# A change to a kernel

A Trainium2 kernel in raw Bass. Each change is traced through the code before it is run; then its result is given, and at the end why.

## The inputs

From the reference program:

~~~python
kernel_name = 'mk_decoder_postln_d1_seqx_r2_6d5044'
~~~

The reference program's inputs, by name, type and shape:

~~~text
x: float32 [8, 512, 512]
ctx_1024: float32 [8, 512, 512]
mask_BxS2_bk0: bool [8, 512]
L0_attn_qkv_w: float32 [512, 1536]
L0_attn_qkv_b: float32 [1536]
L0_attn_out_w: float32 [512, 512]
L0_attn_out_b: float32 [512]
L0_attn_norm1_w: float32 [512]
L0_attn_norm2_w: float32 [512]
L0_attn_mlp_w1: float32 [512, 2048]
L0_attn_mlp_b1: float32 [2048]
L0_attn_mlp_w2: float32 [2048, 512]
L0_attn_mlp_b2: float32 [512]
L0_xattn_ln_x_g: float32 [512]
L0_xattn_ln_x_b: float32 [512]
L0_xattn_ln_l_g: float32 [512]
L0_xattn_ln_l_b: float32 [512]
L0_xattn_q_gamma: float32 [64]
L0_xattn_k_gamma: float32 [64]
L0_xattn_W_q: float32 [512, 512]
L0_xattn_W_kv: float32 [512, 1024]
L0_xattn_W_out: float32 [512, 512]
L0_xattn_b_out: float32 [512]
L0_ffn_w_int8: int32 [512, 512]
L0_ffn_weight_scale: float32 []
L0_ffn_bias: float32 [512]
~~~

## The kernel

This version passes the check below. Parts that the changes do not touch are left out, as marked.

~~~python
from contextlib import ExitStack
import concourse.bass as bass
from concourse import mybir
F32 = mybir.dt.float32
F32R = mybir.dt.float32r
BF16 = mybir.dt.bfloat16
I32 = mybir.dt.int32
ACT = mybir.ActivationFunctionType
ALU = mybir.AluOpType
AX = mybir.AxisListType.X
P = 128
B, L, E = 8, 512, 512
TT = L // P
FT = E // P
H1, D1 = 16, 32
CH = P // D1
NC = H1 // CH
FF = 4 * E
GT = FF // P
H2, D2 = 8, 64
KV = 2 * L
KT = KV // P
SC = L + (L - P) + (L - 2 * P) + (L - 3 * P)
ROUND = 1.5 * 2 ** 23
def plan_banks(fills, before):
    per_turn = fills_of([bank for _, bank in fills])
    at, seen = {}, [0] * 8
    for name, bank in fills:
        at[name] = (bank, seen[bank])
        seen[bank] += 1
    def bank_of(name):
        return at[name][0]
    def count(name, i):
        bank, n = at[name]
        return before[bank] + i * per_turn[bank] + n + 1
    def count_first(bank, i):
        return before[bank] + i * per_turn[bank] + 1
    after = [before[k] + B * per_turn[k] for k in range(8)]
    return bank_of, count, count_first, after
def fills_of(banks):
    banks = list(banks)
    return [banks.count(k) for k in range(8)]
def plus(a, b):
    return [p + q for p, q in zip(a, b)]
def rows(dram, i):
    return dram[bass.ds(i * L, L), :].rearrange("(t p) e -> p t e", p=P)
def per_partition(vec):
    return vec.rearrange("(f p) -> p f", p=P)
def on_all_partitions(vec):
    return vec.rearrange("(a e) -> a e", a=1).to_broadcast([P, vec.shape[0]])
def layer_norm(sb, sem, tag, tiles, eps=1e-5):
# ... lines 52 to 54 left out
    rstd = sb(f"{tag}_rstd", [P, tiles])
    minus_half = sb(f"{tag}_minus_half", [P, tiles])
    stats_ready = sem(f"{tag}_stats_ready")
    aggr_ready = sem(f"{tag}_mean_var_ready")
    var_ready = sem(f"{tag}_var_eps_ready")
    rstd_ready = sem(f"{tag}_rstd_ready")
    preset = sem(f"{tag}_exponent_set")
    def measure(dve, x, t, i):
        dve.bn_stats(stats[:, t, :], x).then_inc(stats_ready, 1)
    def aggregate(dve, i):
        dve.wait_ge(stats_ready, i * tiles + tiles)
        dve.tensor_copy(var[:, :], stats[:, :, 1])
        for t in range(tiles):
            dve.bn_aggr(mean_var[:, t, :], stats[:, t, :]).then_inc(aggr_ready, 1)
        dve.wait_ge(aggr_ready, i * tiles + tiles)
        dve.tensor_scalar(var[:, :], mean_var[:, :, 1], eps, None, ALU.add).then_inc(var_ready, 1)
    def prepare(pool):
        pool.memset(minus_half[:, :], -0.5).then_inc(preset, 1)
        pool.wait_ge(preset, 1)
    def power(pool, i):
        pool.wait_ge(var_ready, i + 1)
        pool.tensor_tensor(rstd[:, :], var[:, :], minus_half[:, :], ALU.pow).then_inc(rstd_ready, 1)
    def apply(dve, out, x, t, i):
        if t == 0:
            dve.wait_ge(rstd_ready, i + 1)
        return dve.tensor_scalar(out, x, mean_var[:, t, 0:1], rstd[:, t:t + 1], ALU.subtract, ALU.mult)
    return {"measure": measure, "aggregate": aggregate, "prepare": prepare, "power": power, "apply": apply}
def three_products(pe, out, lhs, rhs, first, last):
    (lh, ll), (rh, rl) = lhs, rhs
    pe.matmul(out, ll, rh, start=first, stop=False)
# ... lines 85 to 110 stand in the diff
        b_qk = sb("b_qk", [P, 2 * FT])
        b_v = sb("b_v", [P, E])
# ... lines 113 to 345 stand in the diff
    LAG = 2
    SW = 1024
    fills = [(f"g{g}", 4 + g % 4) for g in range(GT)] + [(f"x{f}", 4 + f) for f in range(FT)]
    fills += [(f"y{t}", t) for t in range(TT)]
    full, free, start = banks
    bank_of, count, count_first, after = plan_banks(fills, plus(start, fills_of(4 + f for f in range(FT))))
    with ExitStack() as ctx:
        def sb(name, shape, dt=F32):
            return ctx.enter_context(nc.sbuf_tensor("m_" + name, shape, dt))
        bank = [ctx.enter_context(nc.psum_tensor(f"m_bank{k}", [P, 512], F32)) for k in range(8)]
        w1_h = sb("w1_h", [P, FT, FF], F32R)
        w1_l = sb("w1_l", [P, FT, FF], F32R)
        w2_h = sb("w2_h", [P, GT, E], F32R)
        w2_l = sb("w2_l", [P, GT, E], F32R)
        ident = sb("ident", [P, P])
        w_norm = sb("w_norm", [P, FT])
        b1 = sb("b1", [P, GT])
        b2 = sb("b2", [P, E])
        minus_half = sb("minus_half", [P, TT])
        H = sb("H", [P, TT, E])
        R = sb("R", [P, TT, E])
        HS = sb("HS", [P, TT, E])
        squares = sb("squares", [P, E])
        ss = sb("ss", [P, TT])
        ms = sb("ms", [P, TT])
        rstd = sb("rstd", [P, TT])
        xT_h = sb("xT_h", [P, FT, L], F32R)
        xT_l = sb("xT_l", [P, FT, L], F32R)
        g_f = sb("g_f", [P, RING, L])
        g_h = sb("g_h", [P, RING, L], F32R)
        g_l = sb("g_l", [P, RING, L], F32R)
        stage = R[:, :, :].rearrange("p t e -> p (t e)").rearrange("p (s n) -> p s n", s=2)
        norm = layer_norm(sb, sem, "m_norm", TT)
        loaded = sem("m_constants_loaded")
        preset = sem("m_exponent_set")
        w_loaded = [sem(f"m_weights_loaded{s}") for s in range(2)]
        w_rounded = sem("m_weights_high_ready")
        w_split = sem("m_weights_split")
        h_loaded = sem("m_h_loaded")
        x_loaded = sem("m_x_loaded")
# ... lines 386 to 389 left out
        xh_ready = sem("m_xT_high_ready")
        rh_ready = sem("m_residual_plus_h")
        rb_ready = sem("m_residual_ready")
# ... lines 393 to 399 left out
        pieces = []
        for k in range(FT):
            for s in range(FF // SW):
                c = slice(s * SW, (s + 1) * SW)
                pieces.append((mlp_w1[k * P:(k + 1) * P, c], w1_h[:, k, c], w1_l[:, k, c]))
        for k in range(0, GT, SW // E):
            src = mlp_w2[k * P:(k + SW // E) * P, :].rearrange("(k p) n -> p k n", p=P)
            pieces.append((src, w2_h[:, k:k + SW // E, :], w2_l[:, k:k + SW // E, :]))
        def staged(s, like):
            flat = stage[:, s % 2, :]
            return flat if len(like.shape) == 2 else flat.rearrange("p (k n) -> p k n", n=E)
        @block.sync
        def _(sp):
            for dst, src in ((ident[:, :], ident_d), (w_norm[:, :], per_partition(norm2_w)),
                             (b1[:, :], per_partition(mlp_b1)), (b2[:, :], on_all_partitions(mlp_b2))):
                sp.dma_start(dst, src, allow_slow_non_contiguous=True).then_inc(loaded, 16)
            sp.dma_start(H[:, :, :], rows(h_d, 0)).then_inc(h_loaded, 16)
            for s, (src, hi, _) in enumerate(pieces):
                if s >= 2:
                    sp.wait_ge(w_split, s - 1)
                sp.dma_start(staged(s, hi), src).then_inc(w_loaded[s % 2], 16)
            sp.wait_ge(w_split, len(pieces))
            sp.sem_inc(x1_stored, 1)
            with sp.Fori(0, B) as i:
                sp.wait_ge(x1_stored, i * 16 + 1)
                sp.dma_start(R[:, :, :], rows(x, i)).then_inc(x_loaded, 16)
                sp.wait_ge(hs_ready, i * TT + TT)
                sp.wait_ge(rh_ready, i * TT + TT)
                sp.dma_start(H[:, :, :], rows(h_d, (i + 1) % B)).then_inc(h_loaded, 16)
                sp.wait_ge(x1_ready, i * TT + TT)
                sp.dma_start(rows(x1_d, i), R[:, :, :]).then_inc(x1_stored, 16)
# ... lines 431 to 433 left out
        def _(pool):
            pool.memset(minus_half[:, :], -0.5).then_inc(preset, 1)
            norm["prepare"](pool)
            pool.wait_ge(preset, 1)
            pool.wait_ge(loaded, 16 * 4)
            def invert(i):
                pool.wait_ge(ms_ready, i + 1)
                pool.tensor_tensor(rstd[:, :], ms[:, :], minus_half[:, :], ALU.pow).then_inc(rstd_ready, 1)
            def low(g, i):
                pool.wait_ge(gh_ready, i * GT + g + 1)
                pool.tensor_tensor(g_l[:, g % RING, :], g_f[:, g % RING, :], g_h[:, g % RING, :].bitcast(F32),
                                   ALU.subtract).then_inc(gl_ready, 1)
            invert(0)
            with pool.Fori(0, B) as i:
                for g in range(GT):
                    low(g, i)
                    if g == 3:
                        pool.wait_ge(x_loaded, i * 16 + 16)
                        for t in range(TT):
                            pool.tensor_tensor(R[:, t, :], R[:, t, :], H[:, t, :], ALU.add).then_inc(rh_ready, 1)
                    if g == 4:
                        pool.wait_ge(rh_ready, i * TT + TT)
                        for t in range(TT):
                            pool.tensor_tensor(R[:, t, :], R[:, t, :], b2[:, :], ALU.add).then_inc(rb_ready, 1)
                    if g == 10:
                        invert(i + 1)
                norm["power"](pool, i)
        @block.scalar
        def _(act):
            act.wait_ge(loaded, 16 * 4)
            def square(i):
                act.wait_ge(h_loaded, i * 16 + 16)
                for t in range(TT):
                    if t:
                        act.wait_ge(ss_ready, i * TT + t)
                    act.activation(squares[:, :], H[:, t, :], ACT.Square, accum_out=ss[:, t:t + 1]).then_inc(ss_ready, 1)
            def evacuate(f, bank_full, count, i):
                act.wait_ge(bank_full, count)
                act.activation(xT_h[:, f, :], bank[4 + f][:, :], ACT.Copy, scale=w_norm[:, f:f + 1]).then_inc(xh_ready, 1)
            for s, (_, hi, _) in enumerate(pieces):
                act.wait_ge(w_loaded[s % 2], 16 * (s // 2 + 1))
                act.activation(hi, staged(s, hi), ACT.Copy).then_inc(w_rounded, 1)
            square(0)
            for f in range(FT):
                evacuate(f, full[4 + f], start[4 + f] + 1, 0)
            with act.Fori(0, B) as i:
                for g in range(GT):
# ... lines 481 to 484 left out
                    act.activation(g_f[:, g % RING, :], bank[bank_of(n)][:, :], ACT.Gelu_apprx_tanh, bias=b1[:, g:g + 1])\
                       .then_inc(free[bank_of(n)], 1)
                    if g == 6:
                        square(i + 1)
# ... lines 489 to 492 left out
        def _(dve):
            for s, (_, hi, lo) in enumerate(pieces):
                dve.wait_ge(w_rounded, s + 1)
                dve.tensor_tensor(lo, staged(s, hi), hi.bitcast(F32), ALU.subtract).then_inc(w_split, 1)
            dve.wait_ge(loaded, 16 * 4)
            def scale(i):
                dve.wait_ge(ss_ready, i * TT + TT)
                dve.tensor_scalar(ms[:, :], ss[:, :], 1.0 / E, 1e-6, ALU.mult, ALU.add).then_inc(ms_ready, 1)
                dve.wait_ge(rstd_ready, i + 1)
                for t in range(TT):
                    dve.tensor_scalar(HS[:, t, :], H[:, t, :], rstd[:, t:t + 1], None, ALU.mult).then_inc(hs_ready, 1)
            def evacuate_low(f, i):
                dve.wait_ge(xh_ready, i * FT + f + 1)
                dve.scalar_tensor_tensor(out=xT_l[:, f, :], in0=bank[4 + f][:, :], scalar=w_norm[:, f:f + 1],
                                         in1=xT_h[:, f, :].bitcast(F32), op0=ALU.mult, op1=ALU.subtract)\
# ... lines 508 to 511 left out
            with dve.Fori(0, B) as i:
# ... lines 513 to 521 left out
                dve.wait_ge(rb_ready, i * TT + TT)
# ... lines 523 to 532 left out
                for t in range(TT):
                    norm["apply"](dve, R[:, t, :], R[:, t, :], t, i).then_inc(x1_ready, 1)
        @block.tensor
        def _(pe):
            pe.wait_ge(loaded, 16 * 4)
            def transposes(f, i, bank_free):
                pe.wait_ge(free[4 + f], bank_free)
                pe.wait_ge(hs_ready, i * TT + TT)
                for t in range(TT):
                    ins = pe.transpose(bank[4 + f][:, t * P:(t + 1) * P], HS[:, t, f * P:(f + 1) * P], ident[:, :])
# ... lines 543 to 546 left out
            with pe.Fori(0, B) as i:
                def up(g):
# ... lines 549 to 555 left out
                    for f in range(FT):
                        ins = three_products(pe, out[:, :], (w1_h[:, f, c], w1_l[:, f, c]), (xT_h[:, f, :], xT_l[:, f, :]),
                                             f == 0, f == FT - 1)
                    ins.then_inc(full[bank_of(n)], 1)
                def down(g):
                    pe.wait_ge(gl_ready, i * GT + g + 1)
                    for t in range(TT):
# ... lines 563 to 566 left out
                        ins = three_products(pe, bank[bank_of(n)][:, :], (g_h[:, g % RING, c], g_l[:, g % RING, c]),
# ... lines 568 to 582 left out
def projection_phase(nc, sem, banks, x1_d, ctx_d, a, ident_d, q_d, k_d, v_d):
    N = 3 * TT
    W = H2 * D2
    SW = 1024
    turned = [(f"l{f}", f) for f in range(FT)] + [(f"c{f}", 4 + f) for f in range(FT)]
    fills = [(f"r{n}", n % 4) for n in range(N)] + [(f"v{n}", 4 + n % 4) for n in range(KT)]
    fills += turned + [(f"rT{j}", j % 8) for j in range(N)]
    full, free, start = banks
    bank_of, count, _, after = plan_banks(fills, plus(start, fills_of(range(8))))
    with ExitStack() as ctx:
        def sb(name, shape, dt=F32):
            return ctx.enter_context(nc.sbuf_tensor("p_" + name, shape, dt))
        bank = [ctx.enter_context(nc.psum_tensor(f"p_bank{k}", [P, 512], F32)) for k in range(8)]
# ... lines 596 to 599 left out
        ident = sb("ident", [P, P])
# ... lines 601 to 603 left out
        minus_half = sb("minus_half", [P, N * H2])
        XL = sb("XL", [P, TT, E])
        XC = sb("XC", [P, TT, E])
# ... lines 607 to 609 left out
        cT_h = sb("cT_h", [P, FT, L], F32R)
        cT_l = sb("cT_l", [P, FT, L], F32R)
        R = sb("R", [P, N, W])
        ssq = sb("ssq", [P, N, H2])
        rms = sb("rms", [P, N, H2])
        qT_h = sb("qT_h", [P, FT, L], F32R)
        qT_l = sb("qT_l", [P, FT, L], F32R)
        kT_h = sb("kT_h", [P, FT, KV], F32R)
        kT_l = sb("kT_l", [P, FT, KV], F32R)
        V = sb("V", [P, KT, H2, 2, D2], F32R)
        stage = R[:, 0:4, :].rearrange("p n w -> p (n w)").rearrange("p (s n) -> p s n", s=2)
        sq = t_f
        norm = layer_norm(sb, sem, "p_norm", 2 * TT)
        loaded = sem("p_constants_loaded")
        preset = sem("p_exponent_set")
        prepared = sem("p_gamma_scaled")
        w_loaded = [sem(f"p_weights_loaded{s}") for s in range(2)]
        w_rounded = sem("p_weights_high_ready")
        w_split = sem("p_weights_split")
        x_loaded = sem("p_x1_loaded")
# ... lines 630 to 635 left out
        rb_ready = sem("p_head_mean_square_ready")
        rms_ready = sem("p_head_rms_inverted")
        rn_ready = sem("p_rows_normalized")
        vh_ready = sem("p_values_high_ready")
# ... lines 640 to 643 left out
        consts = [(ident[:, :], ident_d),
# ... lines 645 to 649 left out
        pieces = []
        for k in range(FT):
            pieces.append((a['L0_xattn_W_kv'][k * P:(k + 1) * P, :], wkv_h[:, k, :], wkv_l[:, k, :]))
        for k in range(0, FT, SW // W):
            src = a['L0_xattn_W_q'][k * P:(k + SW // W) * P, :].rearrange("(k p) n -> p k n", p=P)
            pieces.append((src, wq_h[:, k:k + SW // W, :], wq_l[:, k:k + SW // W, :]))
        def staged(s, like):
            flat = stage[:, s % 2, :]
            return flat if len(like.shape) == 2 else flat.rearrange("p (k n) -> p k n", n=W)
# ... lines 659 to 793 left out
                def value_low(n):
                    b = f"v{n}"
                    dve.wait_ge(vh_ready, i * KT + n + 1)
                    dve.tensor_tensor(V[:, n, :, 1, :], bank[bank_of(b)][:, :].rearrange("p (h d) -> p h d", h=H2),
                                      V[:, n, :, 0, :].bitcast(F32), ALU.subtract).then_inc(free[bank_of(b)], 1)
# ... lines 799 to 868 left out
def cross_phase(nc, sem, banks, x1_d, mask_d, a, ident_d, q_d, k_d, v_d, out_d):
    RING = 4
# ... lines 871 to 882 left out
        order = [("s", 0, t) for t in range(TT)] if opening else []
# ... lines 884 to 896 left out
        fills, ring = [], 0
        for what, m, k in order:
# ... lines 899 to 904 left out
    full, free, start = banks
# ... lines 906 to 913 left out
        bank_of, count, _, _ = plan_banks(fills, before)
# ... lines 915 to 929 left out
    with ExitStack() as ctx:
        def sb(name, shape, dt=F32):
            return ctx.enter_context(nc.sbuf_tensor("c_" + name, shape, dt))
        ps = ctx.enter_context(nc.psum_tensor("c_ps", [P, 8, 512], F32))
        bank = [ps[:, k, :] for k in range(8)]
        wo_h = sb("wo_h", [P, FT, E], F32R)
        wo_l = sb("wo_l", [P, FT, E], F32R)
        w_out = sb("w_out", [P, FT, E])
        w_ffn = sb("w_ffn", [P, 3, FT, E], BF16)
        ident = sb("ident", [P, P])
        b_out = sb("b_out", [P, E])
# ... lines 941 to 945 left out
        minus_half = sb("minus_half", [P, TT])
# ... lines 947 to 950 left out
        pT_h = sb("pT_h", [P, RING, L], F32R)
        pT_l = sb("pT_l", [P, RING, L], F32R)
# ... lines 953 to 956 left out
        XB = sb("XB", [P, TT, E])
        XN = sb("XN", [P, TT, E])
# ... lines 959 to 969 left out
        loaded = sem("c_constants_loaded")
        preset = sem("c_pool_constants_set")
# ... lines 972 to 983 left out
        ph_ready = sem("c_pT_high_ready")
# ... lines 985 to 990 left out
        xb_ready = sem("c_x1_with_bias_ready")
# ... lines 992 to 995 left out
        xs_ready = sem("c_x2_scaled")
# ... lines 997 to 1003 left out
        consts = [(ident[:, :], ident_d),
                  (w_out[:, :, :], a['L0_xattn_W_out'].rearrange("(f p) n -> p f n", p=P)),
                  (b_out[:, :], on_all_partitions(a['L0_xattn_b_out'])), (b_ffn[:, :], on_all_partitions(a['L0_ffn_bias'])),
                  (w_scale[:, :], a['L0_ffn_weight_scale'].rearrange("(a e) -> a e", a=1).to_broadcast([P, 1])),
                  (w_int.bitcast(I32), a['L0_ffn_w_int8'].rearrange("(o p) d -> p o d", p=P)),
                  (mask_u8[:, :, :], mask_d.rearrange("(a b) l -> a b l", a=1))]
# ... lines 1010 to 1165 left out
                def invert(m, k):
                    n, at = f"s{m}.{k}", (m % 2) * TT + k
                    dve.wait_ge(free[bank_of(n)], count(n, i) + 1)
                    dve.reciprocal(psums[:, 1, at:at + 1], psums[:, 0, at:at + 1]).then_inc(inv_ready, 1)
# ... lines 1170 to 1335 left out
        def sem(name):
            return ctx.enter_context(nc.semaphore(name))
# ... lines 1338 to 1344 left out
        full = [sem(f"bank_full{k}") for k in range(8)]
        free = [sem(f"bank_free{k}") for k in range(8)]
# ... lines 1347 to 1350 left out
        used = projection_phase(nc, sem, (full, free, used), x1, context, a, a['ident'], q, k, v)
# ... lines 1352 to 1378 left out
~~~

## The check

Each version is built for the chip and then run in the instruction-level simulator with its race detector on. The run must end, and the outputs must be finite and agree with the reference within bounds. A version can fail by a data race, a semaphore race, a deadlock, NaN or inf, wrong values, a read of memory that it has not written, or a refusal by the build. The simulator fills memory that was never written with NaN and refuses most reads of bytes that still belong to an earlier tile. The race detector takes semaphore waits and drains, with what follows from them, as order. Queue order serves between TensorE's matmuls and transposes, except in the row-tile case below; on another engine it does not order a compute instruction's write after an earlier compute instruction's read, whatever the distance. It also counts as data races, when nothing orders them, two engines on one PSUM bank and 32-partition quadrant, reads included; two matmuls from different row tiles of one tiling mode into one bank and quadrant; and two Pool instructions in which different Q7 cores both read or both write the same 16 partitions, the cores being counted from each operand's start partition. A wait on an engine's compute instruction covers its earlier compute instructions. Most reads of SBUF or PSUM bytes last written under another tensor's name are refused, padding included.

## Change 1, to the kernel above

~~~diff
--- before.py
+++ after.py
@@ -85,26 +85,39 @@
     pe.matmul(out, lh, rl, start=False, stop=False)
     return pe.matmul(out, lh, rh, start=False, stop=last)
 def attention_phase(nc, sem, banks, x, qkv_w, qkv_b, out_w, out_b, norm1_w, ident_d, table_d, h_d):
-    def head_banks(h):
-        return [3 * (h % 2) + j for j in range(3)]
-    fills = [(f"x{f}", f) for f in range(FT)]
-    for c in range(NC):
-        fills += [(f"q{c}", 4 + (2 * c) % 4), (f"k{c}", 4 + (2 * c + 1) % 4)]
-    fills += [(f"v{t}", 4 + t) for t in range(TT)]
-    for h in range(H1 + 1):
-        if h < H1:
-            fills += [(f"s{h}.{j}", b) for j, b in enumerate(head_banks(h))]
+    SW = 1024
+    KEYS = ((0,), (1, 3), (2,))
+    SIZES = [sum(L - m * P for m in keys) for keys in KEYS]
+    STARTS = [sum(SIZES[:j]) for j in range(len(KEYS))]
+    order = [("q", 0), ("k", 0)]
+    for h in range(H1):
+        order.append(("s", h))
+        if h % CH == 1 and h > CH:
+            order.append(("n", h // CH - 1))
         if h:
-            fills.append((f"o{h - 1}", 6 + (h - 1) % 2))
-    fills += [(f"y{t}", t) for t in range(TT)]
+            order.append(("o", h - 1))
+        if h // CH < NC - 1 and h % CH < 2:
+            order.append(("kq"[h % CH], h // CH + 1))
+    order += [("o", H1 - 1), ("n", NC - 1)]
+    order += [("x", f) for f in range(FT)] + [("v", t) for t in range(TT)] + [("y", t) for t in range(TT)]
+    fills, ring = [], 0
+    for what, m in order:
+        if what == "s":
+            for j in range(len(KEYS)):
+                fills.append((f"s{m}.{j}", ring % 5))
+                ring += 1
+        elif what != "n":
+            fills.append((f"{what}{m}", {"q": 7, "k": 7, "o": 5 + m % 2, "x": m, "v": 4 + m, "y": m % 4}[what]))
     full, free, start = banks
-    bank_of, count, _, after = plan_banks(fills, start)
+    bank_of, count, _, after = plan_banks(fills, plus(start, fills_of(range(8))))
     with ExitStack() as ctx:
         def sb(name, shape, dt=F32):
             return ctx.enter_context(nc.sbuf_tensor("a_" + name, shape, dt))
         bank = [ctx.enter_context(nc.psum_tensor(f"a_bank{k}", [P, 512], F32)) for k in range(8)]
-        w_qkv = sb("w_qkv", [P, FT, 3 * E])
-        w_out = sb("w_out", [P, FT, E])
+        w_qkv_h = sb("w_qkv_h", [P, FT, 3 * E], F32R)
+        w_qkv_l = sb("w_qkv_l", [P, FT, 3 * E], F32R)
+        w_out_h = sb("w_out_h", [P, FT, E], F32R)
+        w_out_l = sb("w_out_l", [P, FT, E], F32R)
         ident = sb("ident", [P, P])
         table = sb("table", [P, L])
         w_norm = sb("w_norm", [P, FT])
@@ -113,233 +126,371 @@
         b_out = sb("b_out", [P, E])
         minus_half = sb("minus_half", [P, TT])
         X = sb("X", [P, TT, E])
-        XS = sb("XS", [P, TT, E])
-        XB = sb("XB", [P, TT, E])
+        R = sb("R", [P, TT, E])
         squares = sb("squares", [P, E])
         ss = sb("ss", [P, TT])
         ms = sb("ms", [P, TT])
         rstd = sb("rstd", [P, TT])
-        xT = sb("xT", [P, FT, L])
-        qT = sb("qT", [P, FT, L])
-        kz = sb("kz", [P, H1, L])
-        va = sb("va", [P, TT, H1, 2 * D1])
-        pT = sb("pT", [P, 2, SC])
-        o_top = sb("o_top", [P, 2, L])
-        o_norm = sb("o_norm", [P, 2, L])
-        cT = sb("cT", [P, FT, L])
-        loaded = sem("a_weights_loaded")
+        xT_h = sb("xT_h", [P, FT, L], F32R)
+        xT_l = sb("xT_l", [P, FT, L], F32R)
+        whole = sb("whole", [P, 2, L])
+        qT_h = sb("qT_h", [P, 2, L], F32R)
+        qT_l = sb("qT_l", [P, 2, L], F32R)
+        kz_h = sb("kz_h", [P, CH, L], F32R)
+        kz_l = sb("kz_l", [P, CH, L], F32R)
+        V = sb("V", [P, TT, H1, 3 * D1], F32R)
+        pT = sb("pT", [P, SC])
+        pT_h = sb("pT_h", [P, 2, SC], F32R)
+        pT_l = sb("pT_l", [P, 2, SC], F32R)
+        o_parts = [sb(f"o_part{k}", [P, L]) for k in range(3)]
+        cT_h = sb("cT_h", [P, FT, L], F32R)
+        cT_l = sb("cT_l", [P, FT, L], F32R)
+        stage = R[:, :, :].rearrange("p t e -> p (t e)").rearrange("p (s n) -> p s n", s=2)
+        loaded = sem("a_constants_loaded")
         preset = sem("a_constants_set")
+        w_loaded = [sem(f"a_weights_loaded{s}") for s in range(2)]
+        w_rounded = sem("a_weights_high_ready")
+        w_split = sem("a_weights_split")
         x_loaded = sem("a_x_loaded")
+        r_loaded = sem("a_residual_loaded")
         ss_ready = sem("a_squares_summed")
         ms_ready = sem("a_mean_square_ready")
         rstd_ready = sem("a_rstd_ready")
-        xb_ready = sem("a_residual_ready")
+        rb_ready = sem("a_residual_ready")
         xs_ready = sem("a_x_scaled")
-        on_step = sem("a_norm_inverted")
+        xh_ready = sem("a_xT_high_ready")
+        qh_ready = sem("a_q_high_ready")
+        ql_ready = sem("a_q_low_ready")
+        kh_ready = sem("a_k_high_ready")
+        kl_ready = sem("a_k_low_ready")
+        vh_ready = sem("a_v_high_ready")
+        vl_ready = sem("a_v_low_ready")
+        ph_ready = sem("a_p_high_ready")
+        pl_ready = sem("a_p_low_ready")
+        on_step = sem("a_normalization_step")
         c_ready = sem("a_c_chunk_ready")
-        ones_set = sem("a_ones_set")
         h_stored = sem("a_h_stored")
         block = ctx.enter_context(nc.Block())
+        consts = ((ident[:, :], ident_d), (table[:, :], table_d),
+                  (w_norm[:, :], per_partition(norm1_w)), (b_qk[:, :], per_partition(qkv_b[0:2 * E])),
+                  (b_v[:, :], on_all_partitions(qkv_b[2 * E:3 * E])), (b_out[:, :], on_all_partitions(out_b)))
+        pieces = []
+        for f in range(FT):
+            for c in (slice(0, SW), slice(SW, 3 * E)):
+                pieces.append((qkv_w[f * P:(f + 1) * P, c], w_qkv_h[:, f, c], w_qkv_l[:, f, c]))
+        for f in range(0, FT, SW // E):
+            src = out_w[f * P:(f + SW // E) * P, :].rearrange("(k p) n -> p k n", p=P)
+            pieces.append((src, w_out_h[:, f:f + SW // E, :], w_out_l[:, f:f + SW // E, :]))
+        def staged(s, like):
+            if len(like.shape) == 2:
+                return stage[:, s % 2, 0:like.shape[1]]
+            return stage[:, s % 2, :].rearrange("p (k n) -> p k n", n=E)
+        def head_rows(h):
+            return slice((h % CH) * D1, (h % CH + 1) * D1)
+        def piece(j):
+            return slice(STARTS[j], STARTS[j] + SIZES[j])
+        def pieces_done(i, h, j):
+            return (i * H1 + h) * len(KEYS) + j + 1
         @block.sync
         def _(sp):
-            for dst, src in ((ident[:, :], ident_d), (table[:, :], table_d),
-                             (w_norm[:, :], per_partition(norm1_w)), (b_qk[:, :], per_partition(qkv_b[0:2 * E])),
-                             (b_v[:, :], on_all_partitions(qkv_b[2 * E:3 * E])), (b_out[:, :], on_all_partitions(out_b)),
-                             (w_qkv[:, :, :], qkv_w.rearrange("(f p) n -> p f n", p=P)),
-                             (w_out[:, :, :], out_w.rearrange("(f p) n -> p f n", p=P))):
+            sp.dma_start(X[:, :, :], rows(x, 0)).then_inc(x_loaded, 16)
+            for dst, src in consts:
                 sp.dma_start(dst, src, allow_slow_non_contiguous=True).then_inc(loaded, 16)
+            for s, (src, hi, _) in enumerate(pieces):
+                if s >= 2:
+                    sp.wait_ge(w_split, s - 1)
+                sp.dma_start(staged(s, hi), src).then_inc(w_loaded[s % 2], 16)
+            sp.wait_ge(w_split, len(pieces))
             sp.sem_inc(h_stored, 1)
-            sp.dma_start(X[:, :, :], rows(x, 0)).then_inc(x_loaded, 16)
+            sp.wait_ge(full[FT - 1], start[FT - 1] + 1)
+            sp.dma_start(X[:, :, :], rows(x, 1)).then_inc(x_loaded, 16)
             with sp.Fori(0, B) as i:
-                sp.wait_ge(xs_ready, i * TT + TT)
-                sp.wait_ge(xb_ready, i * TT + TT)
-                sp.dma_start(X[:, :, :], rows(x, (i + 1) % B)).then_inc(x_loaded, 16)
-                for t in range(TT):
-                    n = f"y{t}"
-                    sp.wait_ge(free[bank_of(n)], count(n, i) + 1)
-                sp.dma_start(rows(h_d, i), XB[:, :, :]).then_inc(h_stored, 16)
+                sp.wait_ge(h_stored, i * 16 + 1)
+                sp.dma_start(R[:, :, :], rows(x, i)).then_inc(r_loaded, 16)
+                n = f"x{FT - 1}"
+                sp.wait_ge(full[bank_of(n)], count(n, i))
+                sp.dma_start(X[:, :, :], rows(x, (i + 2) % B)).then_inc(x_loaded, 16)
+                n = f"y{TT - 1}"
+                sp.wait_ge(free[bank_of(n)], count(n, i) + 1)
+                sp.dma_start(rows(h_d, i), R[:, :, :]).then_inc(h_stored, 16)
             sp.wait_ge(h_stored, 16 * B + 1)
-            sp.wait_ge(x_loaded, 16 * (B + 1))
+            sp.wait_ge(x_loaded, 16 * (B + 2))
         @block.gpsimd
         def _(pool):
-            nc.gpsimd.memset(minus_half[:, :], -0.5).then_inc(preset, 1)
-            for h in range(H1):
-                nc.gpsimd.memset(kz[:, h, :], 0.0).then_inc(preset, 1)
-            pool.wait_ge(preset, 1 + H1)
-            pool.wait_ge(loaded, 16 * 8)
-            with pool.Fori(0, B) as i:
+            pool.memset(minus_half[:, :], -0.5).then_inc(preset, 1)
+            for k in range(CH):
+                for kz in (kz_h, kz_l):
+                    pool.memset(kz[:, k, :].bitcast(F32), 0.0).then_inc(preset, 1)
+            for t in range(TT):
+                pool.memset(V[:, t, :, 2 * D1:3 * D1].bitcast(F32), 1.0).then_inc(preset, 1)
+            pool.wait_ge(preset, 1 + 2 * CH + TT)
+            pool.wait_ge(loaded, 16 * len(consts))
+            def invert(i):
                 pool.wait_ge(ms_ready, i + 1)
                 pool.tensor_tensor(rstd[:, :], ms[:, :], minus_half[:, :], ALU.pow).then_inc(rstd_ready, 1)
-                pool.wait_ge(x_loaded, i * 16 + 16)
-                pool.wait_ge(h_stored, i * 16 + 1)
-                for t in range(TT):
-                    pool.tensor_tensor(XB[:, t, :], X[:, t, :], b_out[:, :], ALU.add).then_inc(xb_ready, 1)
+            def value_low(t, i):
+                pool.wait_ge(vh_ready, i * TT + t + 1)
+                pool.tensor_tensor(V[:, t, :, D1:2 * D1], whole[:, t % 2, :].rearrange("p (h d) -> p h d", h=H1),
+                                   V[:, t, :, 0:D1].bitcast(F32), ALU.subtract).then_inc(vl_ready, 1)
+            invert(0)
+            for t in range(TT):
+                value_low(t, 0)
+            with pool.Fori(0, B) as i:
+                for what, m in order:
+                    if what == "q":
+                        pool.wait_ge(qh_ready, i * NC + m + 1)
+                        pool.tensor_tensor(qT_l[:, m % 2, :], whole[:, 0, :], qT_h[:, m % 2, :].bitcast(F32), ALU.subtract)\
+                            .then_inc(ql_ready, 1)
+                    elif what == "s":
+                        for j in range(len(KEYS)):
+                            pool.wait_ge(ph_ready, pieces_done(i, m, j))
+                            pool.tensor_tensor(pT_l[:, m % 2, piece(j)], pT[:, piece(j)], pT_h[:, m % 2, piece(j)].bitcast(F32),
+                                               ALU.subtract).then_inc(pl_ready, 1)
+                        if m == 4:
+                            invert(i + 1)
+                        if TT <= m < 2 * TT:
+                            t = m - TT
+                            if t == 0:
+                                pool.wait_ge(r_loaded, i * 16 + 16)
+                            pool.tensor_tensor(R[:, t, :], R[:, t, :], b_out[:, :], ALU.add).then_inc(rb_ready, 1)
+                    elif what == "v":
+                        value_low(m, i + 1)
         @block.scalar
         def _(act):
-            act.wait_ge(loaded, 16 * 8)
-            act.wait_ge(preset, 1 + H1)
-            with act.Fori(0, B) as i:
+            def square(i):
                 act.wait_ge(x_loaded, i * 16 + 16)
                 for t in range(TT):
                     if t:
                         act.wait_ge(ss_ready, i * TT + t)
                     act.activation(squares[:, :], X[:, t, :], ACT.Square, accum_out=ss[:, t:t + 1]).then_inc(ss_ready, 1)
-                for f in range(FT):
-                    n = f"x{f}"
-                    act.wait_ge(full[bank_of(n)], count(n, i))
-                    act.activation(xT[:, f, :], bank[bank_of(n)][:, :], ACT.Copy, scale=w_norm[:, f:f + 1])\
-                       .then_inc(free[bank_of(n)], 1)
-                for c in range(NC):
-                    n = f"q{c}"
-                    act.wait_ge(full[bank_of(n)], count(n, i))
-                    act.activation(qT[:, c, :], bank[bank_of(n)][:, :], ACT.Relu, bias=b_qk[:, c:c + 1])\
-                       .then_inc(free[bank_of(n)], 1)
-                    n = f"k{c}"
-                    act.wait_ge(full[bank_of(n)], count(n, i))
-                    for hh in range(CH):
-                        q = slice(hh * D1, (hh + 1) * D1)
-                        ins = act.activation(kz[q, c * CH + hh, :], bank[bank_of(n)][q, :], ACT.Relu,
-                                             bias=b_qk[q, FT + c:FT + c + 1])
-                    ins.then_inc(free[bank_of(n)], 1)
-                for h in range(H1):
-                    n, c = f"o{h}", h // CH
-                    q = slice((h % CH) * D1, (h % CH + 1) * D1)
-                    act.wait_ge(full[bank_of(n)], count(n, i))
-                    if h % CH == 0 and c >= 2:
-                        act.wait_ge(c_ready, i * NC + c - 1)
-                    act.activation(o_top[q, c % 2, :], bank[bank_of(n)][0:D1, :], ACT.Copy)
-                    act.activation(o_norm[q, c % 2, :], bank[bank_of(n)][D1:2 * D1, :], ACT.Copy)\
-                       .then_inc(free[bank_of(n)], 1)
+            def input_high(f, filled):
+                act.wait_ge(full[f], filled)
+                act.activation(xT_h[:, f, :], bank[f][:, :], ACT.Copy, scale=w_norm[:, f:f + 1]).then_inc(xh_ready, 1)
+            def value_high(t, filled):
+                act.wait_ge(free[4 + t], filled + 1)
+                act.activation(V[:, t, :, 0:D1], whole[:, t % 2, :].rearrange("p (h d) -> p h d", h=H1), ACT.Copy)\
+                   .then_inc(vh_ready, 1)
+            square(0)
+            act.wait_ge(loaded, 16 * len(consts))
+            for f in range(FT):
+                input_high(f, start[f] + 1)
+            for s, (_, hi, _) in enumerate(pieces):
+                act.wait_ge(w_loaded[s % 2], 16 * (s // 2 + 1))
+                act.activation(hi, staged(s, hi), ACT.Copy).then_inc(w_rounded, 1)
+            act.wait_ge(preset, 1 + 2 * CH + TT)
+            for t in range(TT):
+                value_high(t, start[4 + t] + 1)
+            with act.Fori(0, B) as i:
+                for what, m in order:
+                    n = f"{what}{m}"
+                    if what in ("q", "k"):
+                        col = m + (NC if what == "k" else 0)
+                        act.wait_ge(full[7], count(n, i))
+                        if m == 0:
+                            act.wait_ge(vl_ready, (i + 1) * TT)
+                        elif what == "q":
+                            act.wait_ge(ql_ready, i * NC + m)
+                        else:
+                            act.wait_ge(kl_ready, i * H1 + m * CH)
+                        act.activation(whole[:, "qk".index(what), :], bank[7][:, :], ACT.Relu, bias=b_qk[:, col:col + 1])\
+                           .then_inc(free[7], 1)
+                    elif what == "s":
+                        if m >= 2:
+                            o = f"o{m - 2}"
+                            act.wait_ge(full[bank_of(o)], count(o, i))
+                        for j in range(len(KEYS)):
+                            s = f"s{m}.{j}"
+                            act.wait_ge(free[bank_of(s)], count(s, i) + 1)
+                            act.activation(pT_h[:, m % 2, piece(j)], pT[:, piece(j)], ACT.Copy).then_inc(ph_ready, 1)
+                        if m == 2:
+                            square(i + 1)
+                    elif what == "o":
+                        act.wait_ge(full[bank_of(n)], count(n, i))
+                        if m % CH == 0 and m:
+                            act.wait_ge(c_ready, i * NC + m // CH)
+                        for k, part in enumerate(o_parts):
+                            ins = act.activation(part[head_rows(m), :], bank[bank_of(n)][k * D1:(k + 1) * D1, :], ACT.Copy)
+                        ins.then_inc(free[bank_of(n)], 1)
+                    elif what == "x":
+                        input_high(m, count(n, i))
+                    elif what == "v":
+                        value_high(m, count(n, i))
         @block.vector
         def _(dve):
             for k in range(8):
                 dve.sem_inc(free[k], 1)
-            for t in range(TT):
-                nc.vector.memset(va[:, t, :, D1:2 * D1], 1.0).then_inc(ones_set, 1)
-            dve.wait_ge(loaded, 16 * 8)
-            dve.wait_ge(ones_set, TT)
-            with dve.Fori(0, B) as i:
+            def mean_square(i):
                 dve.wait_ge(ss_ready, i * TT + TT)
                 dve.tensor_scalar(ms[:, :], ss[:, :], 1.0 / E, 1e-6, ALU.mult, ALU.add).then_inc(ms_ready, 1)
+            def scale(i):
                 dve.wait_ge(rstd_ready, i + 1)
                 for t in range(TT):
-                    dve.tensor_scalar(XS[:, t, :], X[:, t, :], rstd[:, t:t + 1], None, ALU.mult).then_inc(xs_ready, 1)
-                for t in range(TT):
-                    n = f"v{t}"
-                    dve.wait_ge(full[bank_of(n)], count(n, i))
-                    dve.tensor_tensor(va[:, t, :, 0:D1], bank[bank_of(n)][:, :].rearrange("p (h d) -> p h d", h=H1),
-                                      b_v[:, :].rearrange("p (h d) -> p h d", h=H1), ALU.add).then_inc(free[bank_of(n)], 1)
-                def weigh(h):
-                    if h >= 2:
-                        n = f"o{h - 2}"
+                    dve.tensor_scalar(X[:, t, :], X[:, t, :], rstd[:, t:t + 1], None, ALU.mult).then_inc(xs_ready, 1)
+            def input_low(f, i):
+                dve.wait_ge(xh_ready, i * FT + f + 1)
+                dve.scalar_tensor_tensor(out=xT_l[:, f, :], in0=bank[f][:, :], scalar=w_norm[:, f:f + 1],
+                                         in1=xT_h[:, f, :].bitcast(F32), op0=ALU.mult, op1=ALU.subtract).then_inc(free[f], 1)
+            def values(t, i, filled):
+                dve.wait_ge(full[4 + t], filled)
+                if t >= 2:
+                    dve.wait_ge(vl_ready, i * TT + t - 1)
+                dve.tensor_tensor(whole[:, t % 2, :], bank[4 + t][:, :], b_v[:, :], ALU.add).then_inc(free[4 + t], 1)
+            dve.wait_ge(loaded, 16 * len(consts))
+            mean_square(0)
+            scale(0)
+            for f in range(FT):
+                input_low(f, 0)
+            for s, (_, hi, lo) in enumerate(pieces):
+                dve.wait_ge(w_rounded, s + 1)
+                dve.tensor_tensor(lo, staged(s, hi), hi.bitcast(F32), ALU.subtract).then_inc(w_split, 1)
+            dve.wait_ge(preset, 1 + 2 * CH + TT)
+            for t in range(TT):
+                values(t, 0, start[4 + t] + 1)
+            with dve.Fori(0, B) as i:
+                def split_keys(h):
+                    if h % CH == 0:
+                        dve.wait_ge(free[7], count(f"k{h // CH}", i) + 1)
+                    q = head_rows(h)
+                    dve.tensor_copy(kz_h[q, h % CH, :], whole[q, 1, :]).then_inc(kh_ready, 1)
+                    dve.wait_ge(kh_ready, i * H1 + h + 1)
+                    dve.tensor_tensor(kz_l[q, h % CH, :], whole[q, 1, :], kz_h[q, h % CH, :].bitcast(F32), ALU.subtract)\
+                       .then_inc(kl_ready, 1)
+                for what, m in order:
+                    n = f"{what}{m}"
+                    if what == "q":
+                        dve.wait_ge(free[7], count(n, i) + 1)
+                        dve.tensor_copy(qT_h[:, m % 2, :], whole[:, 0, :]).then_inc(qh_ready, 1)
+                    elif what == "k" and m == 0:
+                        for h in range(CH):
+                            split_keys(h)
+                    elif what == "s":
+                        for j, keys in enumerate(KEYS):
+                            s = f"s{m}.{j}"
+                            b, col, at = bank[bank_of(s)], 0, STARTS[j]
+                            dve.wait_ge(full[bank_of(s)], count(s, i))
+                            if m:
+                                dve.wait_ge(pl_ready, pieces_done(i, m - 1, j))
+                            for size in [L - k * P for k in keys]:
+                                ins = dve.tensor_tensor(pT[:, at:at + size], b[:, col:col + size], table[:, 0:size], ALU.mult)
+                                at, col = at + size, col + size
+                            ins.then_inc(free[bank_of(s)], 1)
+                        c, k = m // CH, m % CH
+                        if c + 1 < NC and k:
+                            for h in {1: (0, 1), 2: (2,), 3: (3,)}[k]:
+                                split_keys((c + 1) * CH + h)
+                        if m == 3:
+                            mean_square(i + 1)
+                        if m == 6:
+                            scale(i + 1)
+                    elif what == "n":
+                        for o in (f"o{m * CH + CH - 1}", f"o{m * CH + CH - 2}"):
+                            dve.wait_ge(free[bank_of(o)], count(o, i) + 1)
+                        top, low, norm = (part[:, :] for part in o_parts)
+                        s = (i * NC + m) * 5
+                        dve.tensor_scalar(norm, norm, 1e-6, None, ALU.add).then_inc(on_step, 1)
+                        dve.tensor_tensor(top, top, low, ALU.add).then_inc(on_step, 1)
+                        dve.wait_ge(on_step, s + 2)
+                        dve.reciprocal(norm, norm).then_inc(on_step, 1)
+                        dve.wait_ge(on_step, s + 3)
+                        dve.tensor_tensor(top, top, norm, ALU.mult).then_inc(on_step, 1)
+                        dve.wait_ge(on_step, s + 4)
+                        dve.tensor_copy(cT_h[:, m, :], top).then_inc(on_step, 1)
+                        dve.wait_ge(on_step, s + 5)
+                        dve.tensor_tensor(cT_l[:, m, :], top, cT_h[:, m, :].bitcast(F32), ALU.subtract).then_inc(c_ready, 1)
+                    elif what == "x":
+                        input_low(m, i + 1)
+                    elif what == "v":
+                        if m == 0:
+                            dve.wait_ge(ql_ready, i * NC + NC)
+                        values(m, i + 1, count(n, i))
+                    elif what == "y":
                         dve.wait_ge(full[bank_of(n)], count(n, i))
-                    at = 0
-                    for j, (b, sizes) in enumerate(zip(head_banks(h), ((L,), (L - P, P), (L - 2 * P,)))):
-                        n = f"s{h}.{j}"
-                        dve.wait_ge(full[b], count(n, i))
-                        col = 0
-                        for m in sizes:
-                            ins = dve.tensor_tensor(pT[:, h % 2, at:at + m], bank[b][:, col:col + m], table[:, 0:m], ALU.mult)
-                            at, col = at + m, col + m
-                        ins.then_inc(free[b], 1)
-                def normalize(c):
-                    last = f"o{c * CH + CH - 1}", f"o{c * CH + CH - 2}"
-                    for n in last:
-                        dve.wait_ge(free[bank_of(n)], count(n, i) + 1)
-                    b = c % 2
-                    s = i * 2 * NC + 2 * c
-                    dve.tensor_scalar(o_norm[:, b, :], o_norm[:, b, :], 1e-6, None, ALU.add).then_inc(on_step, 1)
-                    dve.wait_ge(on_step, s + 1)
-                    dve.reciprocal(o_norm[:, b, :], o_norm[:, b, :]).then_inc(on_step, 1)
-                    dve.wait_ge(on_step, s + 2)
-                    dve.tensor_tensor(cT[:, c, :], o_top[:, b, :], o_norm[:, b, :], ALU.mult).then_inc(c_ready, 1)
-                for h in range(H1):
-                    weigh(h)
-                    if h % CH == 1 and h > CH:
-                        normalize(h // CH - 1)
-                normalize(NC - 1)
-                dve.wait_ge(xb_ready, i * TT + TT)
-                for t in range(TT):
-                    n = f"y{t}"
-                    dve.wait_ge(full[bank_of(n)], count(n, i))
-                    dve.tensor_tensor(XB[:, t, :], bank[bank_of(n)][:, :], XB[:, t, :], ALU.add)\
-                       .then_inc(free[bank_of(n)], 1)
+                        if m == 0:
+                            dve.wait_ge(rb_ready, i * TT + TT)
+                        dve.tensor_tensor(R[:, m, :], bank[bank_of(n)][:, :], R[:, m, :], ALU.add)\
+                           .then_inc(free[bank_of(n)], 1)
         @block.tensor
         def _(pe):
-            pe.wait_ge(loaded, 16 * 8)
+            pe.wait_ge(loaded, 16 * len(consts))
+            def turn_input(f, i, emptied):
+                pe.wait_ge(free[f], emptied)
+                pe.wait_ge(xs_ready, i * TT + TT)
+                for t in range(TT):
+                    ins = pe.transpose(bank[f][:, t * P:(t + 1) * P], X[:, t, f * P:(f + 1) * P], ident[:, :])
+                ins.then_inc(full[f], 1)
+            def project_values(t, emptied):
+                pe.wait_ge(free[4 + t], emptied)
+                c, w = slice(t * P, (t + 1) * P), slice(2 * E, 3 * E)
+                for f in range(FT):
+                    ins = three_products(pe, bank[4 + t][:, :], (xT_h[:, f, c], xT_l[:, f, c]),
+                                         (w_qkv_h[:, f, w], w_qkv_l[:, f, w]), f == 0, f == FT - 1)
+                ins.then_inc(full[4 + t], 1)
+            for f in range(FT):
+                turn_input(f, 0, start[f] + 1)
+            for f in range(FT):
+                pe.wait_ge(free[f], start[f] + 2)
+            pe.wait_ge(w_split, len(pieces))
+            pe.wait_ge(preset, 1 + 2 * CH + TT)
+            for t in range(TT):
+                project_values(t, start[4 + t] + 1)
             with pe.Fori(0, B) as i:
-                def open_bank(n):
-                    pe.wait_ge(free[bank_of(n)], count(n, i))
-                    return bank[bank_of(n)]
-                for f in range(FT):
-                    n = f"x{f}"
-                    out = open_bank(n)
-                    pe.wait_ge(xs_ready, i * TT + TT)
-                    for t in range(TT):
-                        ins = pe.transpose(out[:, t * P:(t + 1) * P], XS[:, t, f * P:(f + 1) * P], ident[:, :])
-                    ins.then_inc(full[bank_of(n)], 1)
-                for f in range(FT):
-                    n = f"x{f}"
-                    pe.wait_ge(free[bank_of(n)], count(n, i) + 1)
-                for c in range(NC):
-                    for which in range(2):
-                        n = "qk"[which] + str(c)
-                        out = open_bank(n)
-                        col = which * E + c * P
+                for what, m in order:
+                    n = f"{what}{m}"
+                    if what in ("q", "k"):
+                        pe.wait_ge(free[7], count(n, i))
+                        col = slice("qk".index(what) * E + m * P, "qk".index(what) * E + (m + 1) * P)
                         for f in range(FT):
-                            ins = pe.matmul(out[:, :], w_qkv[:, f, col:col + P], xT[:, f, :], start=f == 0, stop=f == FT - 1)
+                            ins = three_products(pe, bank[7][:, :], (w_qkv_h[:, f, col], w_qkv_l[:, f, col]),
+                                                 (xT_h[:, f, :], xT_l[:, f, :]), f == 0, f == FT - 1)
+                        ins.then_inc(full[7], 1)
+                    elif what == "s":
+                        if m % CH == 0:
+                            pe.wait_ge(ql_ready, i * NC + m // CH + 1)
+                        pe.wait_ge(kl_ready, i * H1 + m + 1)
+                        c = (m // CH) % 2
+                        for j, keys in enumerate(KEYS):
+                            s = f"s{m}.{j}"
+                            pe.wait_ge(free[bank_of(s)], count(s, i))
+                            col = 0
+                            for t in keys:
+                                size, k, q = L - t * P, slice(t * P, (t + 1) * P), slice(t * P, L)
+                                ins = three_products(pe, bank[bank_of(s)][:, col:col + size],
+                                                     (kz_h[:, m % CH, k], kz_l[:, m % CH, k]),
+                                                     (qT_h[:, c, q], qT_l[:, c, q]), True, True)
+                                col += size
+                            ins.then_inc(full[bank_of(s)], 1)
+                    elif what == "o":
+                        b = bank[bank_of(n)]
+                        pe.wait_ge(free[bank_of(n)], count(n, i))
+                        pe.wait_ge(pl_ready, pieces_done(i, m, len(KEYS) - 1))
+                        if m == 0:
+                            pe.wait_ge(vl_ready, (i + 1) * TT)
+                        for part in (pT_l, pT_h):
+                            at = 0
+                            for t in [t for keys in KEYS for t in keys]:
+                                size = L - t * P
+                                ins = pe.matmul(b[0:3 * D1, t * P:L], V[:, t, m, :], part[:, m % 2, at:at + size],
+                                                start=part is pT_l and at == 0, stop=part is pT_h and at + size == SC,
+                                                skip_group_check=True)
+                                at += size
                         ins.then_inc(full[bank_of(n)], 1)
-                for t in range(TT):
-                    n = f"v{t}"
-                    out = open_bank(n)
-                    for f in range(FT):
-                        ins = pe.matmul(out[:, :], xT[:, f, t * P:(t + 1) * P], w_qkv[:, f, 2 * E:3 * E],
-                                        start=f == 0, stop=f == FT - 1)
-                    ins.then_inc(full[bank_of(n)], 1)
-                def scores(h):
-                    for n in ((f"q{h // CH}", f"k{h // CH}") if h % CH == 0 else ()):
-                        pe.wait_ge(free[bank_of(n)], count(n, i) + 1)
-                    m = 0
-                    for j, keys in enumerate(((0,), (1, 3), (2,))):
-                        n = f"s{h}.{j}"
-                        out = open_bank(n)
-                        col = 0
-                        for m in keys:
-                            size = L - m * P
-                            ins = pe.matmul(out[:, col:col + size], kz[:, h, m * P:(m + 1) * P], qT[:, h // CH, m * P:L],
-                                            start=True, stop=True)
-                            col += size
+                    elif what == "x":
+                        turn_input(m, i + 1, count(n, i))
+                    elif what == "v":
+                        if m == 0:
+                            for f in range(FT):
+                                x_f = f"x{f}"
+                                pe.wait_ge(free[f], count(x_f, i) + 1)
+                        project_values(m, count(n, i))
+                    elif what == "y":
+                        pe.wait_ge(free[bank_of(n)], count(n, i))
+                        if m == 0:
+                            pe.wait_ge(c_ready, i * NC + NC)
+                        c = slice(m * P, (m + 1) * P)
+                        for f in range(FT):
+                            ins = three_products(pe, bank[bank_of(n)][:, :], (cT_h[:, f, c], cT_l[:, f, c]),
+                                                 (w_out_h[:, f, :], w_out_l[:, f, :]), f == 0, f == FT - 1)
                         ins.then_inc(full[bank_of(n)], 1)
-                def values(h):
-                    n = f"o{h}"
-                    out = open_bank(n)
-                    for j in range(3):
-                        s = f"s{h}.{j}"
-                        pe.wait_ge(free[bank_of(s)], count(s, i) + 1)
-                    at = 0
-                    for k, m in enumerate((0, 1, 3, 2)):
-                        size = L - m * P
-                        ins = pe.matmul(out[0:2 * D1, m * P:L], va[:, m, h, :], pT[:, h % 2, at:at + size],
-                                        start=k == 0, stop=k == TT - 1, skip_group_check=True)
-                        at += size
-                    ins.then_inc(full[bank_of(n)], 1)
-                    return ins
-                for h in range(H1 + 1):
-                    if h < H1:
-                        scores(h)
-                    if h == 1:
-                        for t in range(TT):
-                            n = f"v{t}"
-                            pe.wait_ge(free[bank_of(n)], count(n, i) + 1)
-                    if h:
-                        values(h - 1)
-                for t in range(TT):
-                    n = f"y{t}"
-                    out = open_bank(n)
-                    pe.wait_ge(c_ready, i * NC + NC)
-                    for f in range(FT):
-                        ins = pe.matmul(out[:, :], cT[:, f, t * P:(t + 1) * P], w_out[:, f, :], start=f == 0, stop=f == FT - 1)
-                    ins.then_inc(full[bank_of(n)], 1)
     return after
 def mlp_phase(nc, sem, banks, x, h_d, norm2_w, mlp_w1, mlp_b1, mlp_w2, mlp_b2, ident_d, x1_d):
     RING = 4
~~~

### Trace

Step 1. Hunks in order.
- Plan hunk: `head_banks` goes; `KEYS`, `SIZES`, `STARTS` and one `order` list come. Scores ring over banks 0-4, o on 5/6, q and k on 7, x on 0-3, v on 4-7, y on 0-3; the start counts gain one fill per bank.
- Weights `w_qkv`, `w_out` become F32R high/low pairs, staged through `R`.
- Buffers: `XS`, `XB`, `va`, `o_top`, `o_norm` go; `R`, `whole`, split `xT`, `qT`, `kz`, `V`, `pT`, `o_parts`, `cT` come, with about 25 semaphores.
- SP, Pool, ACT, DVE and PE programs are rewritten; x and v of turn i+1 are produced at the end of turn i.

Step 2. Space, bytes per partition. Weights 49152+16384=65536. ident, table, b_v, b_out: 512+2048+2048+2048=6656, giving 72192. X and R 16384: 88576. squares 2048: 90624. xT pair 16384: 107008. whole 4096: 111104. qT 8192: 119296. kz 16384: 135680. V 4*16*96*4=24576: 160256. pT 5120: 165376. pT_h and pT_l 20480: 185856. o_parts 6144: 192000. cT pair 16384: 208384. Small ones 16+32+16+48=112: 208496. The Trainium skill's SBUF page puts usable space at about 208 KiB, 212992. About 4.4 KiB remain; rounding six small tensors up does not use it.

Step 3. Layouts. SIZES = 512, 384+128=512, 256; STARTS 0, 512, 1024; SC = 1280. The o loop walks t = 0,1,3,2 at 0, 512, 896, 1024, matching DVE's writes. Stop falls at 1024+256 = SC, start at `part is pT_l and at == 0`, which covers all 512 columns on 96 partitions. Later matmuls add.
In a score bank with keys (1,3), key 3's start clears bits for the whole bank, but key 1's three products are already issued, so nothing is lost.

Step 4. Counts. The order is q0 k0 s0 k1 s1 o0 q1 s2 o1 s3 o2 s4 o3 k2 s5 n0 o4 q2 ..., then o15 n3, x, v, y. Before the loop x fills banks 0-3 and v fills 4-7, once each, which is `fills_of(range(8))`. First q0 waits free[7] >= start+2, met when v3 is emptied. No drift through `after`.

Step 5. Does staging hang? SP waits `w_split, s - 1` from piece 2. ACT handles pieces after `input_high`, which needs X, constants, Pool's `invert(0)` and DVE's `scale(0)`; none needs a piece. SP sends the second X only after w_split and `full[FT - 1]`, and nothing earlier needs it. Widths 1024 and 512 fit the stage slots. R is reloaded after `w_split, len(pieces)`, later than ACT's and DVE's reads.

Step 6. `whole`: ACT overwrites half 0 for q_m after `ql_ready, i * NC + m`; Pool's subtract waited qh, so DVE's copy is read too. Half 1 for k_m waits `kl_ready, i * H1 + m * CH`: for k2 that is 8, reached at DVE's s3, before s4, so it cannot stick. For m == 0 both wait `vl_ready, (i + 1) * TT`.
DVE's values write half 0 after ql and half 1 without a k wait. Is DVE's own earlier read of half 1 ordered? PE's s15 waits kl = 16 and DVE waits full of s15: ordered. Value tiles 2 and 3 wait vl, which follows vh, hence ACT's read.

Step 7. `kz` has four slots. Heads 4 and 5 are split at DVE's s1, 6 at s2, 7 at s3, each after the full wait on that score, so PE's reads of the old head are complete. Rows stay at `(h % CH) * D1`, so zeros elsewhere survive. kh counts run h+1 in order. qT slot m%2 is rewritten at q_m, after DVE saw scores of chunk m-1, so chunk m-2 is read out. Pool's qT_l follows qh.

Step 8. `pT` is single: DVE's head m waits `pl_ready, pieces_done(i, m - 1, j)`, after ACT's and Pool's reads. Head 0 of turn i+1 skips it, but PE's o15 waited all pl, and n3 waits free of o15. pT_h slot m%2: ACT waits full of o{m-2}; heads 0 and 1 follow ACT's own wait on full of o14 and o15. Pool's pT_l follows ph. Cycle test for s2: DVE needs pl of s1, Pool needs ph of s1, ACT needs DVE's s1 and k1, whose kl = 4 comes with k0. Nothing looks back.

Step 9. V and o_parts. V high is rewritten after full of o15; V low after vh. Ones are set in columns 64-95 and counted in preset, 1+8+4 = 13. ACT's o4 waits c_ready i*NC+1, and n0 waits free of o3 and o2, earlier in every order. o0 of the next turn: full[7] of q0 comes after PE's y, which waits c_ready i*NC+4, so DVE is done with the parts. on_step takes five increments per n, s = (i*NC+m)*5; waits s+2 to s+5 agree with them.

Step 10. X and R. X for turn i+2 loads after full of x3, PE's last read; DVE scales X in place at s6 after ACT's squares at s2, mean at s3, Pool's power at s4. Last turn: square(8) needs nine loads; two before the loop and seven through i=6 supply them. R: load after `h_stored, i * 16 + 1`, Pool's adds at heads 4-7, DVE's y after rb, store after free of y3. rstd and ms rewrites follow later DVE increments, which cover its reads.

Step 11. Bank collisions. ACT's `input_high(f)` and DVE's `input_low(f)` share bank f, but DVE waits xh and alone frees it. v and scores are read by DVE only, q, k, o by ACT only, and PE always waits free. xT rewritten for i+1: full of x_f comes after PE's q3, k3 and earlier v reads.

Step 12. Legality. F32R operands are written through F32R outputs, except zeros and ones memset through `bitcast(F32)`, values exact in any rounding; the Trainium skill does not say whether a builder check objects to that. Pool touches no PSUM. ACT moves 32 partitions from starts 0/32/64. DVE's two SBUF inputs share start partitions. The value rows sum V_h(p_l+p_h) and V_l(p_l+p_h), and the third block sums p, so the result equals the old formula closely.

Step 13. No fault stands. The riskiest new access is DVE's write of `whole[:, 1, :]` for values after its own split reads, closed by PE's `pe.wait_ge(kl_ready, i * H1 + m + 1)` and DVE's wait on full of s15. Residual doubts are the F32 memsets into F32R buffers and the 4.4 KiB space margin. The forecast is a pass.

Verdict before the run: it passes the check (chance of passing: 82 in 100).

### Result

The version passed the check.

## Why change 1 passed

A near version deadlocked:

~~~text
DeadlockException: Deadlock detected!
simulate(): machine quiescent with 26 timeline(s) still parked — deadlock:
  core 0 I-1086: parked on SemWait { wait: SyncWait { sync_type: semaphore, id: 137, ant_name: Some("a_p_low_ready"), wait_mode: sem_ge_reg, wait_value: None, wait_reg: Some("DVE_tmp_1083") }, receive_overhead_ns: 7 }
  core 0 I-1901: parked on SemWait { wait: SyncWait { sync_type: semaphore, id: 137, ant_name: Some("a_p_low_ready"), wait_mode: sem_ge_reg, wait_value: None, wait_reg: Some("PE_tmp_1898") }, receive_overhead_ns: 29 }
[cut]
~~~

From that version to this one:

~~~diff
--- before.py
+++ after.py
@@ -247,5 +247,5 @@
                             pool.tensor_tensor(pT_l[:, m % 2, piece(j)], pT[:, piece(j)], pT_h[:, m % 2, piece(j)].bitcast(F32),
                                                ALU.subtract).then_inc(pl_ready, 1)
-                        if m == 3:
+                        if m == 4:
                             invert(i + 1)
                         if TT <= m < 2 * TT:
@@ -320,7 +320,8 @@
             for k in range(8):
                 dve.sem_inc(free[k], 1)
-            def scale(i):
+            def mean_square(i):
                 dve.wait_ge(ss_ready, i * TT + TT)
                 dve.tensor_scalar(ms[:, :], ss[:, :], 1.0 / E, 1e-6, ALU.mult, ALU.add).then_inc(ms_ready, 1)
+            def scale(i):
                 dve.wait_ge(rstd_ready, i + 1)
                 for t in range(TT):
@@ -336,4 +337,5 @@
                 dve.tensor_tensor(whole[:, t % 2, :], bank[4 + t][:, :], b_v[:, :], ALU.add).then_inc(free[4 + t], 1)
             dve.wait_ge(loaded, 16 * len(consts))
+            mean_square(0)
             scale(0)
             for f in range(FT):
@@ -377,5 +379,7 @@
                             for h in {1: (0, 1), 2: (2,), 3: (3,)}[k]:
                                 split_keys((c + 1) * CH + h)
-                        if m == 5:
+                        if m == 3:
+                            mean_square(i + 1)
+                        if m == 6:
                             scale(i + 1)
                     elif what == "n":
~~~

The place most easily broken is the turn-ahead norm chain threaded through the score heads. After its subtracts for head 4, Pool's `invert(i + 1)` waits `ms_ready`. DVE supplies that in `mean_square(i + 1)` after head 3's scores, which needed `pl_ready` only through head 2. `scale(i + 1)` comes after head 6, whose scores waited for Pool's head 5 subtracts, issued after the invert. Every wait therefore points to work that can finish without the waiter.

In the near version Pool inverted after head 3, while DVE computed `ms` inside `scale(i + 1)` after head 5. Head 5's multiply waits `pl_ready` at `pieces_done(i, m - 1, j)`, that is head 4, and Pool's head 4 subtracts stood behind the invert. DVE waited for Pool and Pool for DVE.

The message shows one wait with a DVE register and one with a PE register, both on `a_p_low_ready`; likely these are DVE at head 5 and PE at `o4`. Pool's wait on `ms_ready` is not in the printed part.

By the code, moving the invert to head 4 alone, or the mean square to head 3 alone, would also open the ring (not run). The deciding rule comes from the code: each engine issues its waits in program order, so the waits across engines must form no ring.

On a chip. No chip run of this version is shown, and a pass in the simulator leaves that open.

The trace in hindsight. The forecast was right. Step 10 lists the deciding order, "ACT's squares at s2, mean at s3, Pool's power at s4" with the scaling at s6, but uses it for X's data order and never tests it against `pl_ready`. Step 8's cycle test covers only s2's `pl`, `ph` and `kl` chain, so the ring through `ms_ready` went unexamined. One reason is wrong: step 10 says that the `ms` rewrite follows DVE increments that cover DVE's reads, but Pool reads `ms`, and DVE's wait on `rstd_ready` in `scale` is what orders the rewrite; The pass settles, for the build and simulator, step 12's doubt about memsets through `bitcast(F32)` and step 2's space total, which recounts to 208496 bytes of about 208 KiB. The closing of `whole` in steps 6 and 13 stands.

To carry over. When a software-pipelined rewrite places next-turn work between per-head steps on several engines, list for each inserted wait which head its producer has reached, and check that this head needs nothing queued behind the wait.
